# A change to a kernel

A Trainium2 kernel in raw Bass. Each change is traced through the code before it is run; then its result is given, and at the end why.

## The inputs

From the reference program:

~~~python
kernel_name = 'mk_xattn_ffn_d4_seqx_r4_2f8135'
~~~

The reference program's inputs, by name, type and shape:

~~~text
x: float32 [8, 112, 512]
ctx_2048: float32 [8, 375, 512]
mask_BxSx4224_bf0: bool [8, 112, 1056]
L0_xattn_wq: float32 [512, 512]
L0_xattn_wk: float32 [512, 512]
L0_xattn_wv: float32 [512, 512]
L0_xattn_wo: float32 [512, 512]
L0_ffn_w_gate: float32 [2048, 512]
L0_ffn_w_up: float32 [2048, 512]
L0_ffn_w_down: float32 [512, 2048]
L1_xattn_wq: float32 [512, 2048]
L1_xattn_wk: float32 [512, 512]
L1_xattn_wv: float32 [512, 512]
L1_xattn_wo: float32 [2048, 512]
L1_xattn_wk_ctx: float32 [512, 512]
L1_xattn_wv_ctx: float32 [512, 512]
L1_xattn_q_norm_w: float32 [128]
L1_xattn_k_norm_w: float32 [128]
L1_ffn_w_gate: float32 [2048, 512]
L1_ffn_w_up: float32 [2048, 512]
L1_ffn_w_down: float32 [512, 2048]
L2_xattn_Wq: float32 [512, 512]
L2_xattn_Wg: float32 [512, 512]
L2_xattn_bg: float32 [512]
L2_xattn_Wkv: float32 [1024, 512]
L2_xattn_Wo: float32 [512, 512]
L2_ffn_weight: float32 [512, 512]
L2_ffn_bias: float32 [512]
L3_xattn_wq: float32 [512, 512]
L3_xattn_bq: float32 [512]
L3_xattn_wkv: float32 [1024, 512]
L3_xattn_bkv: float32 [1024]
L3_xattn_wp: float32 [512, 512]
L3_xattn_bp: float32 [512]
L3_ffn_gate_cp: float32 [8134]
L3_ffn_up_cp: float32 [8134]
L3_ffn_down_cp: float32 [8134]
~~~

## The kernel

This version passes the check below. Parts that the changes do not touch are left out, as marked.

~~~python
from contextlib import ExitStack
import concourse.bass as bass
from concourse import mybir
F32 = mybir.dt.float32
BF16 = mybir.dt.bfloat16
ALU = mybir.AluOpType
ACT = mybir.ActivationFunctionType
AX = mybir.AxisListType.X
RADD = bass.bass_isa.ReduceOp.add
P = 128
NB, T, D = 8, 112, 512
S, SP, NS = 375, 125, 3
KT = D // P
SK = S + T
F = 2048
FT, FC = F // P, F // 512
HD, NH, NG = 128, 16, 4
HW = 32
MAGIC = 12582912.0
LN_EPS = 1e-5
NCTRL = int(F * D / 128.9)
WF = KT * F
# ... lines 23 to 29 stand in the diff
        self.count, self.before, last = {}, {}, {}
        for i in range(tiles + max(lag for _, lag in order)):
# ... lines 32 to 38 stand in the diff
        eng.wait_ge(self.sem_drained, self.count[b, n])
    def wait_free(self, eng, b, n):
        if self.before[b, n] is not None:
            eng.wait_ge(self.sem_drained, self.before[b, n])
class Chain:
    def __init__(self, sem):
        self.eng, self.sem, self.n = None, sem, 0
    def on(self, eng):
        self.eng = eng
        return self
    def __call__(self, ins):
        self.n += 1
        ins.then_inc(self.sem, 1)
        self.eng.wait_ge(self.sem, self.n)
class Area:
    def __init__(self, region, at=0):
        self.region, self.at = region, at
    def get(self, n, /, rows=P, dt=F32, **dims):
        words = n if dt is F32 else (n + 1) // 2
        assert self.at + words <= self.region.shape[1], (self.at + words, self.region.shape)
        v = self.region[0:rows, self.at:self.at + words]
        self.at += words
        if dt is not F32:
            v = v.bitcast(dt)
        if dims:
            names = " ".join(dims)
            v = v.rearrange(f"p ({names}) -> p {names}", **dims)
        return v
def transposes(pe, pieces, idn):
    for dst, src in pieces:
        k = src.shape[0]
        ins = pe.transpose(dst, src, idn[0:k, 0:k])
    return ins
def product(pe, dst, pairs):
    for k, (lhs, rhs) in enumerate(pairs):
        ins = pe.matmul(dst, lhs, rhs, start=k == 0, stop=k == len(pairs) - 1)
    return ins
def build(nc, io, out, upto=8):
    with ExitStack() as ctx:
# ... lines 78 to 82 left out
        def sem(name):
            if name not in sems:
                sems[name] = ctx.enter_context(nc.semaphore(name))
            return sems[name]
        psum = ctx.enter_context(nc.psum_tensor("psum", [P, 8 * 512], F32))
        bank = [psum[:, i * 512:(i + 1) * 512] for i in range(8)]
        X = sb("X", [P, NB * D])
        R0 = sb("R0", [P, 24576])
        R1 = sb("R1", [P, 12288])
        WK = sb("WK", [P, 11264])
        small = sb("small", [P, 3200 // 4])
        xr = X[0:T, :].rearrange("p (b d) -> p b d", b=NB)
# ... lines 95 to 104 left out
        ws = sm.get(8)
        thr = sm.get(16, m=8, c=2)
        stats = sm.get(6)
        mv = sm.get(4, s=2, c=2)
        rv = sm.get(4, s=2, c=2)
        tok = sm.get(64)
# ... lines 111 to 116 left out
        d_w = dram("d_w", [6, P, WF], BF16)
        d_w2 = dram("d_w2", [P, KT * D])
        d_wi = dram("d_wi", [2, P, KT * D], BF16)
        d_ws = dram("d_ws", [2, T, D])
# ... lines 121 to 128 stand in the diff
            return rs
# ... lines 130 to 139 stand in the diff
        def context_stored(eng):
            for name, count in PROLOGUE_STORES[:5]:
                eng.wait_ge(sem(name), 16 * count)
        def prologue_stored(eng):
# ... lines 144 to 161 stand in the diff
            return dve.tensor_scalar(dst, x, mv[0:rows, k % 2, 0:1], rv[0:rows, k % 2, 1:2],
                                     ALU.subtract, ALU.mult)
        def add_to_x(dve, ring, b, scale=None, x=None):
            ring.wait_filled(dve, b, "y")
            x = xr[:, b, :] if x is None else x
            y = ring.bank["y"][0:x.shape[0], :]
            if scale is None:
                ins = dve.tensor_tensor(x, y, x, ALU.add)
            else:
                ins = dve.scalar_tensor_tensor(x, y, scale, x, ALU.mult, ALU.add)
            ins.then_inc(ring.sem_drained, 1)
        def iterations(lags, tiles=NB):
            for i in range(tiles + lags - 1):
                yield [i - lag if 0 <= i - lag < tiles else None for lag in range(lags)]
        def pieces(i):
            at = P * i
            while at < P * (i + 1):
                b = at // T
                z = min(P * (i + 1), T * (b + 1))
                yield b, slice(at - T * b, z - T * b), slice(at - P * i, z - P * i)
                at = z
# ... lines 183 to 196 left out
        def context_part():
# ... lines 198 to 221 left out
            def filled(eng):
                act_ring.wait_filled(eng, NB - 1, f"T_{NS - 1}")
                dve_ring.wait_filled(eng, NB - 1, "kv_1")
            def drained(eng):
                act_ring.wait_drained(eng, NB - 1, f"T_{NS - 1}")
                dve_ring.wait_drained(eng, NB - 1, "kv_1")
# ... lines 228 to 260 left out
            def pe(pe):
                for b in range(NB):
                    pe.wait_ge(sem(f"context_ctxT{b % 2}"), 16 * (b // 2 + 1))
                    for name in steps:
# ... lines 265 to 270 left out
                        ring = dve_ring if kind in ("k2", "v3", "kv") else act_ring
# ... lines 272 to 287 left out
                        else:
# ... lines 289 to 292 left out
                            for c in range(2):
                                cols = slice((2 * j + c) * P, (2 * j + c + 1) * P)
# ... lines 295 to 431 left out
        def weights_part():
# ... lines 433 to 539 left out
            def dve(dve):
                link = dve_chain.on(dve)
                for k in range(NGROUP):
# ... lines 543 to 547 left out
                    for j in range(4):
                        cols, t = slice(j * P, (j + 1) * P), 4 * g + j
# ... lines 550 to 552 left out
                    for j in range(4):
                        cols, t = slice(j * P, (j + 1) * P), 4 * g + j
# ... lines 555 to 599 left out
        def attention0(stage, n):
            W = Area(R1)
            wq, wk, wv, wo = (W.get(KT * D, kt=KT, e=D) for _ in range(4))
            A = Area(WK)
            xn = A.get(D, rows=T)
# ... lines 605 to 614 left out
            scale = float(D) ** -0.5
# ... lines 616 to 622 left out
            def sync(sp, batches):
                if 0 in batches:
                    x_ready(sp, n)
                for b in batches:
                    if b >= 2:
                        act_ring.wait_filled(sp, b - 2, "s")
                    sp.dma_start(ctxT[:, b % 2], io.ctxT[:, b]).then_inc(sem(f"{stage}_ctxT{b % 2}"), 16)
                    if b >= 2:
                        dve_ring.wait_filled(sp, b - 2, "o")
                    sp.dma_start(ctxV[:, b % 2], io.ctx[b].rearrange("(n p) d -> p n d", p=SP)
                                 ).then_inc(sem(f"{stage}_ctxV{b % 2}"), 16)
# ... lines 634 to 710 left out
            def dve(dve):
# ... lines 712 to 714 left out
                for b0, b1, b2 in iterations(3):
# ... lines 716 to 730 left out
                    if b0 is not None:
                        if b0:
                            act_ring.wait_filled(dve, b0 - 1, "xnT")
                        ln_apply(dve, n, b0, xn).then_inc(sem(f"{stage}_xn"), 1)
                        if b0 + 1 < NB:
                            ln_stats(dve, link, n, b0 + 1)
                    if b1 is not None:
                        act_ring.wait_filled(dve, b1, "s")
                        link(dve.tensor_reduce(nmax, act_ring.bank["s"][0:T, 0:SK], AX, ALU.max, negate=True))
                        dve.tensor_scalar(nmax, nmax, scale, None, ALU.mult).then_inc(sem(f"{stage}_max"), 1)
                    if b2 is not None:
                        add_to_x(dve, dve_ring, b2)
            def pool(pool):
                x_ready(pool, n)
                link = pool_chain.on(pool)
# ... lines 746 to 774 stand in the diff
            both = [g for c in range(FC) for g in ([gates[c], hT_g[c]] if hadamard else [gates[c], hiTs[c]])]
# ... lines 776 to 813 stand in the diff
                    if hadamard:
                        for c in range(FC):
                            if b2 is not None:
# ... lines 817 to 823 stand in the diff
                            if b3 is not None:
                                quantize_down(pe, b3, c)
                    if b0 is not None:
# ... lines 827 to 846 stand in the diff
                            act_ring.wait_filled(act, b1, f"g{c}")
                            act.wait_ge(sem(f"{stage}_scales"), b1 + 1)
# ... lines 849 to 863 stand in the diff
                    if hadamard:
                        for c in range(FC):
                            if b2 is not None:
# ... lines 867 to 873 stand in the diff
                                drain_bf16(b3, f"hi{c}", hiT[:, 4 * c:4 * c + 4, :])
                    if b0 is not None:
                        drain_bf16(b0, "xiT", xiT)
# ... lines 877 to 898 stand in the diff
                        act_ring.wait_filled(dve, b - 1, "xiT")
                    dve.tensor_scalar(xi, xn, -MAGIC, 127.0, ALU.add, ALU.min).then_inc(sem(f"{stage}_xi"), 1)
                def quantize_h(b, src):
                    s = b % 2
                    dve.wait_ge(sem(f"{stage}_scales"), b + 1)
                    link(dve.tensor_scalar(hm, hm, ch[:, b % 3:b % 3 + 1], 1e-5, ALU.mult, ALU.max))
# ... lines 905 to 921 stand in the diff
                        for c in range(FC):
                            piece = h[:, c * 512:(c + 1) * 512]
                            act_ring.wait_drained(dve, b1, f"g{c}")
# ... lines 925 to 938 stand in the diff
                                link(dve.tensor_reduce(hmax[:, c:c + 1], piece, AX, ALU.max,
                                                       apply_absolute_value=True))
                        if not hadamard:
# ... lines 942 to 966 stand in the diff
            kT = R.get(NG * S, g=NG, k=S)
            kTn = R.get(2 * NG * T, s=2, g=NG, t=T)
            later = R.get(T, rows=T, dt=BF16)
            W = Area(R0, 12288)
            wo = W.get(WF, ft=FT, e=D)
            wk, wv = W.get(KT * D, kt=KT, e=D), W.get(KT * D, kt=KT, e=D)
            A = Area(WK)
            xn = A.get(D, rows=T)
# ... lines 975 to 1004 left out
            for g, h in slots:
# ... lines 1006 to 1019 left out
                if h == 2:
# ... lines 1021 to 1025 left out
                    if g == 3:
                        fill(act_order, act_banks, "kT", 0, 3)
                        fill(act_order, act_banks, "vn", 0, 2)
# ... lines 1029 to 1032 left out
                    b, j = group(0, g, -1)
                    fill(act_order, act_banks, f"oT{j}", b, 3)
            for i in range(NB + 2):
                for name, lag in rotations:
                    if 0 <= i - lag < NB:
# ... lines 1038 to 1044 stand in the diff
                for a in range(4):
                    sp.dma_start(wo[:, 4 * a:4 * a + 4, :], io.wo1[:, 4 * a:4 * a + 4, :]
                                 ).then_inc(sem(f"{stage}_weights"), 16)
                sp.dma_start(wk, io.wk1).then_inc(sem(f"{stage}_weights"), 16)
                sp.dma_start(wv, io.wv1).then_inc(sem(f"{stage}_weights"), 16)
            def sync(sp, load_next):
                x_ready(sp, n)
                for dst, src in ((cos, io.cos), (sin, io.sin), (r1[:, 0, 0:T], io.causal)):
                    sp.dma_start(dst, src).then_inc(sem(f"{stage}_tables"), 16)
                sp.dma_start(cq, io.qnw.to_broadcast([T, P])).then_inc(sem(f"{stage}_tables"), 16)
                sp.dma_start(ck, io.knw_row.to_broadcast([T, P])).then_inc(sem(f"{stage}_tables"), 16)
                for b in range(NB):
                    if b == 2:
                        load_next(sp)
                    for g in range(NG):
                        cols, k = slice(g * HD, (g + 1) * HD), NG * b + g
                        if b:
                            act_ring.wait_filled(sp, b - 1, f"s{4 * g + 3}")
                            sp.wait_ge(sem(f"{stage}_ctxK"), 16 * k)
                        sp.dma_start(kT[:, g, :], d_k1[:, b, g * S:(g + 1) * S]).then_inc(sem(f"{stage}_ctxK"), 16)
                        if b:
                            dve_ring.wait_filled(sp, b - 1, f"o{g}")
                            sp.wait_ge(sem(f"{stage}_ctxV"), 16 * k)
                        sp.dma_start(ctxV[:, :, cols], d_v1[:, b].rearrange("p (n e) -> p n e", n=NS)[:, :, cols]
                                     ).then_inc(sem(f"{stage}_ctxV"), 16)
            def context_at(b, g):
                return 16 * (NG * b + g + 1) if b else 16 * NG
            def pe(pe):
# ... lines 1073 to 1094 left out
                for i in range(NB + 2):
                    for g, h in slots:
# ... lines 1097 to 1141 left out
                        if live((b, j)):
                            m, cols = j // 4, slice(j // 4 * HD, (j // 4 + 1) * HD)
# ... lines 1144 to 1189 left out
                                act.copy(vnew[:, i % 2, :], act_ring.bank["vn"][0:T, :]).then_inc(act_ring.sem_drained, 1)
# ... lines 1191 to 1193 left out
            def dve(dve):
# ... lines 1195 to 1228 left out
                for i in range(NB + 2):
                    for g, h in slots:
# ... lines 1231 to 1259 left out
                        if live((i, 0)):
                            if (g, h) == (0, 3):
                                ln_stats(dve, link, n, i)
                            if (g, h) == (1, 0):
                                if i:
                                    act_ring.wait_filled(dve, i - 1, "xnT")
                                ln_apply(dve, n, i, xn).then_inc(sem(f"{stage}_xn"), 1)
# ... lines 1267 to 1276 left out
            def pool(pool):
# ... lines 1278 to 1283 left out
                for i in range(NB + 2):
                    for g in range(NG):
                        b, j = group(i, g, 2)
                        if live((b, j)):
                            norms(turn[b, f"q{j}"], rq[:, (NG * b + j) % 3, :], float(HD) ** -0.5)
                        if g == 0 and live((i, 0)):
# ... lines 1290 to 1296 stand in the diff
            A = Area(WK)
            xn = A.get(D, rows=T)
            xnT = A.get(KT * T, kt=KT, t=T)
            low, ex = A.get(D, rows=T), A.get(D, rows=T)
# ... lines 1301 to 1313 left out
            def load(sp):
                for w, src in ((wq, io.wq2), (wg, io.wg2), (wo, io.wo2)):
                    sp.dma_start(w, src).then_inc(sem(f"{stage}_weights"), 16)
            def sync(sp):
                x_ready(sp, n)
                sp.dma_start(bg, io.bg2.to_broadcast([T, D])).then_inc(sem(f"{stage}_bias"), 16)
                for b in range(NB):
                    if b >= 2:
                        dve_ring.wait_filled(sp, b - 2, "a1")
                    sp.dma_start(kv[:, b % 2], d_kv2[:, b].rearrange("p (c e) -> p c e", c=KT)
                                 ).then_inc(sem(f"{stage}_kv{b % 2}"), 16)
            def pe(pe):
                x_ready(pe, n)
                pe.wait_ge(sem(f"{stage}_weights"), 48)
                for b0, b1, b2, b3 in iterations(4):
# ... lines 1329 to 1351 left out
                    if b3 is not None:
                        pe.wait_ge(sem(f"{stage}_o"), b3 + 1)
                        act_ring.wait_free(pe, b3, "oT")
# ... lines 1355 to 1361 left out
                    if b3 is not None:
                        act_ring.wait_drained(pe, b3, "oT")
                        dve_ring.wait_free(pe, b3, "y")
# ... lines 1365 to 1441 left out
        def ternary_layer(stage, n):
            w = Area(R1, 6144).get(KT * D, kt=KT, e=D)
            A = Area(WK)
            xn = A.get(D, rows=T)
# ... lines 1446 to 1450 left out
            def load(sp):
                sp.dma_start(w.rearrange("p a b -> p (a b)"), d_w2).then_inc(sem(f"{stage}_weights"), 16)
            def sync(sp):
                x_ready(sp, n)
                sp.dma_start(bias, io.bias2.to_broadcast([T, D])).then_inc(sem(f"{stage}_bias"), 16)
# ... lines 1456 to 1498 left out
        def attention3(stage, n):
            W = Area(R1, 8192)
# ... lines 1501 to 1550 left out
            def sync(sp, load_next):
                x_ready(sp, n)
                sp.dma_start(bq, io.bq3.to_broadcast([T, D])).then_inc(sem(f"{stage}_bias"), 16)
                sp.dma_start(bp, io.bp3.to_broadcast([T, D])).then_inc(sem(f"{stage}_bias"), 16)
                for b in range(NB):
                    if b >= 2:
                        s_ring.wait_filled(sp, b - 2, f"s{NH - 1}")
                    sp.dma_start(kT[:, b % 2], d_k3[:, b].rearrange("p (c k) -> p c k", c=KT)
                                 ).then_inc(sem(f"{stage}_ctxK{b % 2}"), 16)
                    if b >= 2:
                        o_ring.wait_filled(sp, b - 2, "o")
                    sp.dma_start(V[b % 2], d_v3[:, b].rearrange("p (n e) -> p n e", n=NS)
                                 ).then_inc(sem(f"{stage}_ctxV{b % 2}"), 16)
                    if 1 <= b <= 3:
                        load_next(sp, b - 1)
# ... lines 1566 to 1735 left out
        def spline_ffn(stage, n):
            W = Area(R0)
            wg, wu = (W.get(WF, kt=KT, f=F) for _ in range(2))
            wd = W.get(WF, ft=FT, e=D)
            xf = [Area(R1, at + D * k).get(D) for at, count in ((2 * NS * D + 2 * NH * T, 3), (11264, 2), (0, 2))
                  for k in range(count)]
            A = Area(WK)
            xn = A.get(D)
            xnT = A.get(KT * P, kt=KT, t=P)
            th = A.get(2 * 512, s=2, f=512)
            gc = A.get(2 * 512, s=2, f=512)
            h = A.get(F)
            hT = A.get(FT * P, ft=FT, t=P)
            order = [g for c in range(FC) for g in ((f"g{c}", 1), (f"h{c}", 2))]
# ... lines 1750 to 1753 left out
            arrived = []
            for i in range(NT):
                arrived.append(16 * len(list(pieces(i))) + (arrived[i - 2] if i >= 2 else 0))
            def load(sp, m):
                w = (wg, wu, wd)[m]
                sp.dma_start(w.rearrange("p a b -> p (a b)"), d_sp[m]).then_inc(sem(f"{stage}_weights"), 16)
            def sync(sp):
                for i in range(NT):
                    if i >= 2:
                        sp.wait_ge(sem(f"{stage}_x{i % 2}"), arrived[i - 2])
                    if i >= 5:
                        updates[n - 1].wait_drained(sp, NB - 2, "y")
                    for b, of, to in pieces(i):
                        updates[n - 1].wait_drained(sp, b, "y")
                        sp.dma_start(xf[i][to, :], xr[of, b, :]).then_inc(sem(f"{stage}_x{i % 2}"), 16)
                for i in range(NT):
                    dve_ring.wait_drained(sp, i, "y")
                    sp.dma_start(rows[P * i:P * (i + 1), :], xf[i]).then_inc(sem("stored"), 16)
                sp.wait_ge(sem("stored"), 16 * NT)
            def pe(pe):
                x_ready(pe, n)
                pe.wait_ge(sem(f"{stage}_weights"), 48)
                for b0, b1, b2 in iterations(3, NT):
                    for c in range(FC):
                        if b1 is not None:
                            act_ring.wait_drained(pe, b1, "xnT")
                            for w, ring, g in ((wg, act_ring, f"g{c}"), (wu, dve_ring, f"u{c}")):
                                ring.wait_free(pe, b1, g)
                                product(pe, ring.bank[g][:, :],
                                        [(xnT[:, kt, :], w[:, kt, c * 512:(c + 1) * 512]) for kt in range(KT)]
                                        ).then_inc(ring.sem_filled, 1)
                        if b2 is not None:
                            dve_ring.wait_drained(pe, b2, f"u{FC - 1}")
# ... lines 1787 to 1795 left out
                    if b2 is not None:
                        act_ring.wait_drained(pe, b2, f"h{FC - 1}")
# ... lines 1798 to 1800 left out
            def act(act):
# ... lines 1802 to 1806 left out
                for b0, b1, b2 in iterations(3, NT):
                    for c in range(FC):
                        if b1 is not None:
                            act_ring.wait_filled(act, b1, f"g{c}")
                            k = FC * b1 + c - 2
                            if k >= 0:
                                dve_ring.wait_drained(act, k // FC, f"u{k % FC}")
# ... lines 1814 to 1817 left out
                        if b2 is not None:
                            drain(b2, f"h{c}", hT[:, 4 * c:4 * c + 4, :])
                    if b0 is not None:
                        drain(b0, "xnT", xnT)
            def dve(dve):
                x_ready(dve, n)
                link = dve_chain.on(dve)
                def stats(i):
                    dve.wait_ge(sem(f"{stage}_x{i % 2}"), arrived[i])
                    ln_stats(dve, link, n, i, xf[i])
                stats(0)
                for b0, b1, b2 in iterations(3, NT):
                    if b0 is not None:
                        if b0:
                            act_ring.wait_filled(dve, b0 - 1, "xnT")
                        ln_apply(dve, n, b0, xn, xf[b0]).then_inc(sem(f"{stage}_xn"), 1)
                        if b0 + 1 < NT:
                            stats(b0 + 1)
                    if b1 is not None:
                        for c in range(FC):
                            piece = h[:, c * 512:(c + 1) * 512]
# ... lines 1839 to 1844 left out
                            dve.tensor_tensor(piece, dve_ring.bank[f"u{c}"][:, :], piece, ALU.mult
                                              ).then_inc(dve_ring.sem_drained, 1)
                    if b2 is not None:
                        add_to_x(dve, dve_ring, b2, 0.5, xf[b2])
            def pool(pool):
                x_ready(pool, n)
                link = pool_chain.on(pool)
                for b in range(NT):
                    ln_power(pool, link, n, b, P)
# ... lines 1854 to 1860 stand in the diff
        def _(sp):
            context["sync"](sp)
            weights["loads"](sp)
            sp.wait_ge(sem("k3_stored"), 16 * NB)
            for b in range(NB):
                sp.dma_start(xr[:, b, :], io.x[b]).then_inc(sem("x_loaded"), 16)
            stages[0]["sync"](sp, range(2))
            weights["stores"](sp)
# ... lines 1869 to 1881 stand in the diff
                stages[6]["sync"](sp, stages[7]["load"])
            if upto < 8:
                for b in range(NB):
                    updates[upto - 1].wait_drained(sp, b, "y")
                    sp.dma_start(out[b], xr[:, b, :]).then_inc(sem("stored"), 16)
                sp.wait_ge(sem("stored"), 16 * NB)
            else:
                stages[7]["sync"](sp)
        @block.tensor
        def _(pe):
# ... lines 1892 to 1897 left out
        def _(act):
# ... lines 1899 to 1903 left out
        def _(dve):
# ... lines 1905 to 1910 left out
        def _(pool):
# ... lines 1912 to 1915 left out
def spline_grid():
    import numpy as np
    step = (NCTRL - 1.0) / (F * D - 1.0)
# ... lines 1919 to 1921 left out
def spline_constants():
    import numpy as np
    first, g, step = spline_grid()
# ... lines 1925 to 1949 left out
def kernel(**inputs):
# ... lines 1951 to 1961 left out
    first, _, _ = spline_grid()
# ... lines 1963 to 2002 left out
~~~

## The check

Each version is built for the chip and then run in the instruction-level simulator with its race detector on. The run must end, and the outputs must be finite and agree with the reference within bounds. A version can fail by a data race, a semaphore race, a deadlock, NaN or inf, wrong values, a read of memory that it has not written, or a refusal by the build. The simulator fills memory that was never written with NaN and refuses most reads of bytes that still belong to an earlier tile.

## Change 1, to the kernel above

~~~diff
--- before.py
+++ after.py
@@ -23,7 +23,7 @@
 NT = NB * T // P
 KEYS = [(0, SP), (SP, SP), (2 * SP, SP), (S, T)]
 class Ring:
-    def __init__(self, filled, drained, banks, order, tiles=NB):
+    def __init__(self, filled, drained, banks, order, tiles=NB, base=0):
         self.sem_filled, self.sem_drained = filled, drained
         slot = {n: banks[j % len(banks)][0] for j, (n, _) in enumerate(order)}
         self.bank = {n: banks[j % len(banks)][1] for j, (n, _) in enumerate(order)}
@@ -32,7 +32,7 @@
             for n, lag in order:
                 if 0 <= i - lag < tiles:
                     self.before[i - lag, n] = last.get(slot[n])
-                    self.count[i - lag, n] = last[slot[n]] = len(self.count) + 1
+                    self.count[i - lag, n] = last[slot[n]] = base + len(self.count) + 1
     def wait_filled(self, eng, b, n):
         eng.wait_ge(self.sem_filled, self.count[b, n])
     def wait_drained(self, eng, b, n):
@@ -121,8 +121,11 @@
         d_sp = dram("d_sp", [3, P, WF])
         def rings(stage, a_banks, a_order, d_banks, d_order, o_banks=None, o_order=None, tiles=NB):
             def ring(tag, banks, order):
-                return Ring(sem(f"{stage}_{tag}_filled"), sem(f"{stage}_{tag}_drained"),
-                            [(i, bank[i]) for i in banks], order, tiles)
+                shared = tag if stage not in ("context", "att3b") else f"{stage}_{tag}"
+                r = Ring(sem(f"{shared}_filled"), sem(f"{shared}_drained"), [(i, bank[i]) for i in banks], order, tiles,
+                         rounds.get(shared, 0))
+                rounds[shared] = rounds.get(shared, 0) + len(r.count)
+                return r
             rs = [ring("act", a_banks, a_order), ring("dve", d_banks, d_order)]
             if o_order:
                 rs.append(ring("out", o_banks, o_order))
@@ -130,10 +133,14 @@
         PROLOGUE_STORES = [("k1_stored", NB), ("v1_stored", NB), ("kv2_stored", NB), ("k3_stored", NB),
                            ("v3_stored", NB), ("ternary_stored", 6), ("w2_stored", 1),
                            ("wi_stored", 2), ("wscale_stored", 2)] + [(f"spline_stored{i}", 12) for i in range(4)]
+        rounds = {}
         dve_chain, pool_chain = Chain(sem("dve_step")), Chain(sem("pool_step"))
         updates = []
+        TILES = [NB, NT, NB, NT, NB, NB, NB, NT]
         def x_ready(eng, n):
-            if n:
+            if n in (2, 4):
+                eng.wait_ge(sem(f"{'ffn0' if n == 2 else 'ffn1'}_back"), 16 * sum(len(list(pieces(i))) for i in range(NT)))
+            elif n:
                 updates[n - 1].wait_drained(eng, NB - 1, "y")
             else:
                 context_stored(eng)
@@ -144,18 +151,18 @@
             for name, count in PROLOGUE_STORES:
                 eng.wait_ge(sem(name), 16 * count)
         def ln_stats(dve, link, n, b, x=None):
-            k, x = NB * n + b, xr[:, b, :] if x is None else x
+            k, x = sum(TILES[:n]) + b, xr[:, b, :] if x is None else x
             rows = x.shape[0]
             link(dve.bn_stats(stats[0:rows, :], x))
             dve.bn_aggr(mv[0:rows, k % 2, :], stats[0:rows, :]).then_inc(sem("variance"), 1)
         def ln_power(pool, link, n, b, rows=T):
-            k = NB * n + b
+            k = sum(TILES[:n]) + b
             pool.wait_ge(sem("variance"), k + 1)
             link(pool.tensor_scalar(rv[0:rows, k % 2, 0:1], mv[0:rows, k % 2, 1:2], 1.0, LN_EPS, ALU.mult, ALU.add))
             pool.tensor_tensor(rv[0:rows, k % 2, 1:2], rv[0:rows, k % 2, 0:1], neghalf[0:rows, 0:1],
                                ALU.pow).then_inc(sem("rstd"), 1)
         def ln_apply(dve, n, b, dst, x=None):
-            k, x = NB * n + b, xr[:, b, :] if x is None else x
+            k, x = sum(TILES[:n]) + b, xr[:, b, :] if x is None else x
             rows = x.shape[0]
             dve.wait_ge(sem("rstd"), k + 1)
             dve.wait_ge(sem("variance"), k + 1)
@@ -746,29 +753,33 @@
                 for b in range(NB):
                     ln_power(pool, link, n, b)
             return dict(load=load_weights, sync=sync, pe=pe, act=act, dve=dve, pool=pool)
-        def ternary_ffn(stage, n, m0, qb, silu, hadamard):
+        def ternary_ffn(stage, n, m0, qb, silu, hadamard, last_values=None):
             W = Area(R0)
             wg, wu = (W.get(WF, dt=BF16, kt=KT, f=F) for _ in range(2))
             wd = W.get(WF, dt=BF16, ft=FT, e=D)
             A = Area(WK)
-            xn = A.get(D, rows=T)
-            xi = A.get(D, rows=T, dt=BF16)
-            xiT = A.get(KT * T, dt=BF16, kt=KT, t=T)
-            th = A.get(2 * 512, rows=T, s=2, f=512)
-            gc = A.get(2 * 512, rows=T, s=2, f=512) if silu else None
-            h = A.get(F, rows=T)
-            hi = A.get(F, rows=T, dt=BF16)
-            hiT = A.get(FT * T, dt=BF16, ft=FT, t=T)
+            xn = A.get(D)
+            xi = A.get(D, dt=BF16)
+            xiT = A.get(KT * P, dt=BF16, kt=KT, t=P)
+            th = A.get(2 * 512, s=2, f=512)
+            h = A.get(F)
+            hi = A.get(F, dt=BF16)
+            hiT = A.get(FT * P, dt=BF16, ft=FT, t=P)
             if hadamard:
                 R = Area(R1, 11264)
                 had = R.get(P)
-                hT = A.get(FT * T, ft=FT, t=T)
+                hT = A.get(FT * P, ft=FT, t=P)
                 fw = Area(R0, 12288)
-                w0, w1 = fw.get(F, rows=T), fw.get(F, rows=T)
-            amax, cx, rx = tok[0:T, 0:2], tok[0:T, 2:6], tok[0:T, 6:7]
-            half, ch, chr_, hmax = tok[0:T, 7:9], tok[0:T, 9:12], tok[0:T, 12:13], tok[0:T, 13:17]
-            hm, rh, ysc = tok[0:T, 17:18], tok[0:T, 18:19], tok[0:T, 20:22]
+                w0, w1 = fw.get(F), fw.get(F)
+            amax, cx, rx = tok[:, 0:2], tok[:, 2:6], tok[:, 6:7]
+            half, ch, chr_, hmax = tok[:, 7:9], tok[:, 9:12], tok[:, 12:13], tok[:, 13:17]
+            hm, rh, ysc = tok[:, 17:18], tok[:, 18:19], tok[:, 20:22]
             H = 1 if hadamard else 0
+            xf = ([Area(R0, 21504 + D * k).get(D) for k in range(6)] if hadamard else
+                  [Area(R1, 8192 + D * k).get(D) for k in range(6)]) + [Area(R1, 11648).get(D)]
+            arrived = []
+            for i in range(NT):
+                arrived.append(16 * len(list(pieces(i))) + (arrived[i - 2] if i >= 2 else 0))
             hT_g = [(f"h{c}", 2) for c in range(FC)] if hadamard else []
             gates = [(f"g{c}", 1) for c in range(FC)]
             hiTs = [(f"hi{c}", 2 + H) for c in range(FC)]
@@ -776,38 +787,64 @@
             if hadamard:
                 both += [(f"w{c}", 2) for c in range(FC)] + hiTs
             act_ring, dve_ring = rings(stage, range(5), both + [("xiT", 0)],
-                                       range(5, 8), [(f"u{c}", 1) for c in range(FC)] + [("y", 2 + H)])
-            updates.append(dve_ring)
+                                       range(5, 8), [(f"u{c}", 1) for c in range(FC)] + [("y", 2 + H)], tiles=NT)
+            updates.append(None)
+            DVE_COLS, POOL_COLS = slice(0, 80), slice(80, P)
+            def butterflies(eng, link, cols):
+                src, dst = w0, w1
+                for k in range(4):
+                    a, o = (v.rearrange("p (g two c q) -> p g two c q", two=2, c=1 << k, q=P)[:, :, :, :, cols]
+                            for v in (src, dst))
+                    eng.tensor_tensor(o[:, :, 0], a[:, :, 0], a[:, :, 1], ALU.add)
+                    ins = eng.tensor_tensor(o[:, :, 1], a[:, :, 0], a[:, :, 1], ALU.subtract)
+                    if k < 3:
+                        link(ins)
+                    src, dst = dst, src
+                return ins
             def load(sp):
                 for m, w in enumerate((wg, wu, wd)):
                     v = w.rearrange("p a b -> p (a b)")
                     sp.dma_start(v, d_w[m0 + m]).then_inc(sem(f"{stage}_weights"), 16)
                 if hadamard:
                     sp.dma_start(had, io.hadamard).then_inc(sem(f"{stage}_weights"), 16)
+            def sync(sp):
+                if hadamard:
+                    last_values(sp)
+                for i in range(NT):
+                    if i >= 2:
+                        sp.wait_ge(sem(f"{stage}_x{i % 2}"), arrived[i - 2])
+                    for b, of, to in pieces(i):
+                        updates[n - 1].wait_drained(sp, b, "y")
+                        sp.dma_start(xf[i][to, :], xr[of, b, :]).then_inc(sem(f"{stage}_x{i % 2}"), 16)
+            def back(sp):
+                for i in range(NT):
+                    dve_ring.wait_drained(sp, i, "y")
+                    for b, of, to in pieces(i):
+                        sp.dma_start(xr[of, b, :], xf[i][to, :]).then_inc(sem(f"{stage}_back"), 16)
             def quantize_down(pe, b, c):
                 pe.wait_ge(sem(f"{stage}_hi"), b + 1)
                 act_ring.wait_free(pe, b, f"hi{c}")
                 dst = act_ring.bank[f"hi{c}"][:, :].bitcast(BF16)
-                transposes(pe, [(dst[:, j * T:(j + 1) * T], hi[:, (4 * c + j) * P:(4 * c + j + 1) * P])
+                transposes(pe, [(dst[:, j * P:(j + 1) * P], hi[:, (4 * c + j) * P:(4 * c + j + 1) * P])
                                 for j in range(4)], identb).then_inc(act_ring.sem_filled, 1)
             def pe(pe):
                 x_ready(pe, n)
                 pe.wait_ge(sem(f"{stage}_weights"), 16 * (3 + H))
-                for bs in iterations(3 + H):
+                for bs in iterations(3 + H, NT):
                     b0, b1, b2, b3 = bs[0], bs[1], bs[2], bs[2 + H]
                     for c in range(FC):
                         if b1 is not None:
                             act_ring.wait_drained(pe, b1, "xiT")
                             for w, ring, g in ((wg, act_ring, f"g{c}"), (wu, dve_ring, f"u{c}")):
                                 ring.wait_free(pe, b1, g)
-                                product(pe, ring.bank[g][0:T, :],
+                                product(pe, ring.bank[g][:, :],
                                         [(xiT[:, kt, :], w[:, kt, c * 512:(c + 1) * 512]) for kt in range(KT)]
                                         ).then_inc(ring.sem_filled, 1)
                         if hadamard and b2 is not None:
                             dve_ring.wait_drained(pe, b2, f"u{FC - 1}")
                             act_ring.wait_free(pe, b2, f"h{c}")
                             dst = act_ring.bank[f"h{c}"]
-                            transposes(pe, [(dst[:, j * T:(j + 1) * T], h[:, (4 * c + j) * P:(4 * c + j + 1) * P])
+                            transposes(pe, [(dst[:, j * P:(j + 1) * P], h[:, (4 * c + j) * P:(4 * c + j + 1) * P])
                                             for j in range(4)], ident).then_inc(act_ring.sem_filled, 1)
                         if not hadamard and b3 is not None:
                             quantize_down(pe, b3, c)
@@ -817,7 +854,7 @@
                                 act_ring.wait_drained(pe, b2, f"h{c}")
                                 act_ring.wait_free(pe, b2, f"w{c}")
                                 for j in range(4):
-                                    ins = product(pe, act_ring.bank[f"w{c}"][0:T, j * P:(j + 1) * P],
+                                    ins = product(pe, act_ring.bank[f"w{c}"][:, j * P:(j + 1) * P],
                                                   [(hT[:, 4 * c + j, :], had)])
                                 ins.then_inc(act_ring.sem_filled, 1)
                         for c in range(FC):
@@ -827,20 +864,20 @@
                         pe.wait_ge(sem(f"{stage}_xi"), b0 + 1)
                         act_ring.wait_free(pe, b0, "xiT")
                         dst = act_ring.bank["xiT"][:, :].bitcast(BF16)
-                        transposes(pe, [(dst[:, kt * T:(kt + 1) * T], xi[:, kt * P:(kt + 1) * P])
+                        transposes(pe, [(dst[:, kt * P:(kt + 1) * P], xi[:, kt * P:(kt + 1) * P])
                                         for kt in range(KT)], identb).then_inc(act_ring.sem_filled, 1)
                     if b3 is not None:
                         act_ring.wait_drained(pe, b3, f"hi{FC - 1}")
                         dve_ring.wait_free(pe, b3, "y")
-                        product(pe, dve_ring.bank["y"][0:T, :], [(hiT[:, ft, :], wd[:, ft, :]) for ft in range(FT)]
+                        product(pe, dve_ring.bank["y"][:, :], [(hiT[:, ft, :], wd[:, ft, :]) for ft in range(FT)]
                                 ).then_inc(dve_ring.sem_filled, 1)
             def act(act):
                 x_ready(act, n)
                 def drain_bf16(b, g, dst):
                     act_ring.wait_filled(act, b, g)
-                    src = act_ring.bank[g][:, :].bitcast(BF16)[:, 0:4 * T].rearrange("p (j t) -> p j t", j=4)
+                    src = act_ring.bank[g][:, :].bitcast(BF16)[:, 0:4 * P].rearrange("p (j t) -> p j t", j=4)
                     act.copy(dst, src).then_inc(act_ring.sem_drained, 1)
-                for bs in iterations(3 + H):
+                for bs in iterations(3 + H, NT):
                     b0, b1, b2, b3 = bs[0], bs[1], bs[2], bs[2 + H]
                     for c in range(FC):
                         if b1 is not None:
@@ -849,15 +886,13 @@
                             k = FC * b1 + c - 2
                             if k >= 0:
                                 dve_ring.wait_drained(act, k // FC, f"u{k % FC}")
-                            src = act_ring.bank[f"g{c}"][0:T, :]
-                            if silu:
-                                act.copy(gc[:, c % 2, :], src)
-                            act.activation(th[:, c % 2, :], src, ACT.Tanh, scale=half[:, b1 % 2:b1 % 2 + 1]
-                                           ).then_inc(act_ring.sem_drained, 1)
+                            src = act_ring.bank[f"g{c}"][:, :]
+                            act.activation(th[:, c % 2, :], src, ACT.Silu if silu else ACT.Tanh,
+                                           scale=half[:, b1 % 2:b1 % 2 + 1]).then_inc(act_ring.sem_drained, 1)
                         if hadamard and b2 is not None:
                             act_ring.wait_filled(act, b2, f"h{c}")
                             act.copy(hT[:, 4 * c:4 * c + 4, :],
-                                     act_ring.bank[f"h{c}"][:, 0:4 * T].rearrange("p (j t) -> p j t", j=4)
+                                     act_ring.bank[f"h{c}"][:, :].rearrange("p (j t) -> p j t", j=4)
                                      ).then_inc(act_ring.sem_drained, 1)
                         if not hadamard and b3 is not None:
                             drain_bf16(b3, f"hi{c}", hiT[:, 4 * c:4 * c + 4, :])
@@ -867,7 +902,7 @@
                                 act_ring.wait_filled(act, b2, f"w{c}")
                                 if c == 0 and b2:
                                     act.wait_ge(sem(f"{stage}_hi"), b2)
-                                act.copy(w0[:, c * 512:(c + 1) * 512], act_ring.bank[f"w{c}"][0:T, :]
+                                act.copy(w0[:, c * 512:(c + 1) * 512], act_ring.bank[f"w{c}"][:, :]
                                          ).then_inc(act_ring.sem_drained, 1)
                         for c in range(FC):
                             if b3 is not None:
@@ -877,22 +912,24 @@
             def dve(dve):
                 x_ready(dve, n)
                 link = dve_chain.on(dve)
-                ln_stats(dve, link, n, 0)
+                def stats(i):
+                    dve.wait_ge(sem(f"{stage}_x{i % 2}"), arrived[i])
+                    ln_stats(dve, link, n, i, xf[i])
+                stats(0)
                 def quantize_x(b):
-                    link(ln_apply(dve, n, b, xn))
+                    link(ln_apply(dve, n, b, xn, xf[b]))
                     link(dve.tensor_reduce(amax[:, 0:1], xn, AX, ALU.max, apply_absolute_value=True))
                     s = b % 2
                     link(dve.tensor_scalar(cx[:, s:s + 1], amax[:, 0:1], 1e-5, 1.0 / qb, ALU.max, ALU.mult))
                     link(dve.reciprocal(rx, cx[:, s:s + 1]))
-                    link(dve.tensor_scalar(half[:, s:s + 1], cx[:, s:s + 1], ws[0:T, m0:m0 + 1], 0.5, ALU.mult, ALU.mult))
+                    link(dve.tensor_scalar(half[:, s:s + 1], cx[:, s:s + 1], ws[:, m0:m0 + 1], 1.0 if silu else 0.5,
+                                           ALU.mult, ALU.mult))
                     c3 = ch[:, b % 3:b % 3 + 1]
                     if silu:
-                        link(dve.scalar_tensor_tensor(chr_, cx[:, s:s + 1], half[:, s:s + 1],
-                                                      ws[0:T, m0 + 1:m0 + 2], ALU.mult, ALU.mult))
-                        dve.tensor_scalar(c3, chr_, float(F) ** -0.5, None, ALU.mult
-                                          ).then_inc(sem(f"{stage}_scales"), 1)
+                        dve.tensor_scalar(c3, cx[:, s:s + 1], ws[:, m0 + 1:m0 + 2], float(F) ** -0.5,
+                                          ALU.mult, ALU.mult).then_inc(sem(f"{stage}_scales"), 1)
                     else:
-                        dve.tensor_scalar(c3, cx[:, s:s + 1], ws[0:T, m0 + 1:m0 + 2], 0.5,
+                        dve.tensor_scalar(c3, cx[:, s:s + 1], ws[:, m0 + 1:m0 + 2], 0.5,
                                           ALU.mult, ALU.mult).then_inc(sem(f"{stage}_scales"), 1)
                     link(dve.tensor_scalar(xn, xn, rx, MAGIC, ALU.mult, ALU.add))
                     if b:
@@ -905,17 +942,17 @@
                     link(dve.tensor_scalar(hm, hm, 1.0 / qb, None, ALU.mult))
                     link(dve.reciprocal(rh, hm))
                     link(dve.tensor_scalar(rh, rh, ch[:, b % 3:b % 3 + 1], None, ALU.mult))
-                    link(dve.tensor_scalar(ysc[:, s:s + 1], hm, ws[0:T, m0 + 2:m0 + 3], None, ALU.mult))
+                    link(dve.tensor_scalar(ysc[:, s:s + 1], hm, ws[:, m0 + 2:m0 + 3], None, ALU.mult))
                     link(dve.tensor_scalar(src, src, rh, MAGIC, ALU.mult, ALU.add))
                     if b:
                         act_ring.wait_filled(dve, b - 1, f"hi{FC - 1}")
                     dve.tensor_scalar(hi, src, -MAGIC, 127.0, ALU.add, ALU.min).then_inc(sem(f"{stage}_hi"), 1)
-                for bs in iterations(3 + H):
+                for bs in iterations(3 + H, NT):
                     b0, b1, b2, b3 = bs[0], bs[1], bs[2], bs[2 + H]
                     if b0 is not None:
                         quantize_x(b0)
-                        if b0 + 1 < NB:
-                            ln_stats(dve, link, n, b0 + 1)
+                        if b0 + 1 < NT:
+                            stats(b0 + 1)
                     if b1 is not None:
                         if b1 and not hadamard:
                             dve.wait_ge(sem(f"{stage}_hi"), b1)
@@ -925,14 +962,12 @@
                             if silu:
                                 if hadamard and b2 is not None:
                                     act_ring.wait_filled(dve, b2, f"h{c}")
-                                link(dve.scalar_tensor_tensor(piece, th[:, c % 2, :], 1.0, gc[:, c % 2, :],
-                                                              ALU.add, ALU.mult))
                                 dve_ring.wait_filled(dve, b1, f"u{c}")
-                                dve.tensor_tensor(piece, dve_ring.bank[f"u{c}"][0:T, :], piece, ALU.mult
+                                dve.tensor_tensor(piece, dve_ring.bank[f"u{c}"][:, :], th[:, c % 2, :], ALU.mult
                                                   ).then_inc(dve_ring.sem_drained, 1)
                             else:
                                 dve_ring.wait_filled(dve, b1, f"u{c}")
-                                dve.scalar_tensor_tensor(piece, th[:, c % 2, :], 1.0, dve_ring.bank[f"u{c}"][0:T, :],
+                                dve.scalar_tensor_tensor(piece, th[:, c % 2, :], 1.0, dve_ring.bank[f"u{c}"][:, :],
                                                          ALU.add, ALU.mult).then_inc(dve_ring.sem_drained, 1)
                             dve_ring.wait_drained(dve, b1, f"u{c}")
                             if not hadamard:
@@ -942,25 +977,24 @@
                             link(dve.tensor_reduce(hm, hmax, AX, ALU.max))
                             quantize_h(b1, h)
                     if hadamard and b2 is not None:
-                        src, dst = w0, w1
                         act_ring.wait_drained(dve, b2, f"w{FC - 1}")
-                        for k in range(4):
-                            step = P << k
-                            a = src.rearrange("p (g two s) -> p g two s", two=2, s=step)
-                            o = dst.rearrange("p (g two s) -> p g two s", two=2, s=step)
-                            dve.tensor_tensor(o[:, :, 0, :], a[:, :, 0, :], a[:, :, 1, :], ALU.add)
-                            link(dve.tensor_tensor(o[:, :, 1, :], a[:, :, 0, :], a[:, :, 1, :], ALU.subtract))
-                            src, dst = dst, src
-                        link(dve.tensor_reduce(hm, src, AX, ALU.max, apply_absolute_value=True))
-                        quantize_h(b2, src)
+                        link(butterflies(dve, link, DVE_COLS))
+                        dve.wait_ge(sem(f"{stage}_crossed"), b2 + 1)
+                        link(dve.tensor_reduce(hm, w0, AX, ALU.max, apply_absolute_value=True))
+                        quantize_h(b2, w0)
                     if b3 is not None:
-                        add_to_x(dve, dve_ring, b3, ysc[:, b3 % 2:b3 % 2 + 1])
+                        add_to_x(dve, dve_ring, b3, ysc[:, b3 % 2:b3 % 2 + 1], xf[b3])
             def pool(pool):
                 x_ready(pool, n)
                 link = pool_chain.on(pool)
-                for b in range(NB):
-                    ln_power(pool, link, n, b)
-            return dict(load=load, sync=lambda sp: None, pe=pe, act=act, dve=dve, pool=pool)
+                ln_power(pool, link, n, 0, P)
+                for b0, b1, b2 in iterations(3, NT):
+                    if b0 is not None and b0 + 1 < NT:
+                        ln_power(pool, link, n, b0 + 1, P)
+                    if hadamard and b2 is not None:
+                        act_ring.wait_drained(pool, b2, f"w{FC - 1}")
+                        butterflies(pool, link, POOL_COLS).then_inc(sem(f"{stage}_crossed"), 1)
+            return dict(load=load, sync=sync, back=back, pe=pe, act=act, dve=dve, pool=pool)
         def attention1(stage, n):
             R = Area(R1)
             wq = R.get(WF, kt=KT, f=F)
@@ -1038,7 +1072,8 @@
                         turn[i - lag, name] = len(turn)
             act_ring, dve_ring = rings(stage, act_banks, act_order, dve_banks, dve_order)
             updates.append(dve_ring)
-            def load_early(sp):
+            def load_early(sp, turn_over):
+                turn_over(sp)
                 updates[0].wait_drained(sp, NB - 1, "y")
                 for kt in range(KT):
                     sp.dma_start(wq[:, kt, :], io.wq1[:, kt, :]).then_inc(sem(f"{stage}_weights"), 16)
@@ -1290,7 +1325,7 @@
                             ln_power(pool, link, n, i)
                         if g == 2 and live((i, 0)):
                             norms(turn[i, "kn"], rk, 1.0)
-            return dict(load=load_early, sync=sync, pe=pe, act=act, dve=dve, pool=pool)
+            return dict(load=load_early, sync=sync, last_values=lambda sp: act_ring.wait_filled(sp, NB - 1, "vn"), pe=pe, act=act, dve=dve, pool=pool)
         def attention2(stage, n):
             W = Area(R1)
             wq, wg, wo = (W.get(KT * D, kt=KT, e=D) for _ in range(3))
@@ -1854,7 +1889,7 @@
             return dict(load=load, sync=sync, pe=pe, act=act, dve=dve, pool=pool)
         context, weights = context_part(), weights_part()
         stages = [attention0("att0", 0), ternary_ffn("ffn0", 1, 0, 127.0, False, False), attention1("att1", 2),
-                  ternary_ffn("ffn1", 3, 3, 128.0, True, True), attention2("att2", 4), ternary_layer("layer", 5),
+                  ternary_ffn("ffn1", 3, 3, 128.0, True, True, lambda sp: stages[2]["last_values"](sp)), attention2("att2", 4), ternary_layer("layer", 5),
                   attention3("att3", 6), spline_ffn("ffn3", 7)]
         block = ctx.enter_context(nc.Block())
         @block.sync
@@ -1869,13 +1904,17 @@
             prologue_stored(sp)
             stages[1]["load"](sp)
             stages[0]["sync"](sp, range(2, NB))
-            stages[2]["load"](sp)
+            stages[2]["load"](sp, stages[1]["sync"])
+            stages[1]["back"](sp)
             if upto > 2:
                 stages[2]["sync"](sp, stages[3]["load"])
             if upto > 3:
+                stages[3]["sync"](sp)
                 x_ready(sp, 3)
                 for n in (4, 5, 6):
                     stages[n]["load"](sp)
+            if upto > 3:
+                stages[3]["back"](sp)
             for n in range(4, min(upto, 6)):
                 stages[n]["sync"](sp)
             if upto > 6:
~~~

### Trace

1. The diff in order.
- `Ring` takes `base`, added to every count.
- `rings` names semaphores by tag alone (`act_filled`, `dve_drained`, ...) for every stage but "context" and "att3b", and accumulates `rounds`.
- `x_ready` waits on `ffn0_back` or `ffn1_back` for n = 2 and 4. LayerNorm indices use `sum(TILES[:n])`.
- `ternary_ffn` runs 7 tiles of 128 rows on copies `xf`, and gains `sync` and `back`.
- Gate: `ACT.Silu` replaces tanh with `gc`. New scales.
- Butterflies split: columns 0:80 on Vector, 80:128 on Pool, semaphore `ffn1_crossed`.
- attention1: `load_early` takes `turn_over`; it exports `last_values`. The sync block gains the `sync` and `back` calls.

2. Do the shared ring counts join up? A ring hands out `base + 1 .. base + len(count)`, and `rounds` adds `len(r.count)`. For ffn0, dve order u0..u3,y over 7 tiles is 35 fills, each with one `then_inc`, and 35 drains: four products plus `add_to_x` per tile. The act ring has g, hi, xiT: 9 × 7 = 63 both ways. For ffn1 act it is g, h, w, hi, xiT: 17 × 7 = 119. The stages list builds stages in execution order, so bases rise with time. `before` restarts at None, so bank reuse rests on `x_ready`.

3. Can a later stage increment a shared semaphore while an earlier one still owes? Leaving ffn1, the last `hi3` drain feeds the y product, then `add_to_x`, then `back`, then `x_ready(4)`. All act increments precede it. Stage 1 entry waits for attention0's last y. Whether `weights_part` calls `rings`, and which engine drains there, is in left-out lines, as are some attention drains; nothing printed shows a mismatch.

4. TILES: bases 0, 8, 15, 23, 30, 38, 46, 54. At n = 2, b = 0: k = 15, variance wait 16. Stages 0 and 1 supplied 8 + 7 = 15, so the first new aggregate makes 16. The old `NB * n` would have asked for 17; all three helpers changed together. Slot k % 2: k = 14 then 15, alternation kept. At stage 7, k = 54, with 54 before it. No miscount.

5. Pieces: tile 0 is b0 rows 0:112 and b1 0:16; tile 3 is b3 48:112 and b4 0:64; tile 6 is b6 96:112 and b7 0:112. Two each, 14 in all, so `x_ready` waits 224 and `back` gives 14 × 16 = 224. `arrived` = 32,32,64,64,96,96,128. Tile i's copy is issued only after `arrived[i - 2]`, so the full count on each parity semaphore belongs to known DMAs; the Trainium skill's DMA page warns of partial counts with two in flight, and this wait is for their full sum. `back` writes the same X bytes only after tile i's y, which needed the load.

6. Space for ffn0 `xf`: R1 8192..11264 and 11648..12160, within 12288. attention0's four matrices end at 4 × 2048 = 8192. attention1's early `wq` is 0..8192, so it can load while `xf` lives. Its `kT` starts at 8192, but is written in `sync` after `x_ready(sp, n)`, which is after 224 on `ffn0_back`, full completion of the reads.

7. Space for ffn1 `xf`: R0 21504..24576. attention1 has wo 12288..20480, wk ..22528, wv ..24576. Does the first copy run over live wk/wv? `last_values` waits for the fill of (7, "vn"), the last wv product; `kn` feeds the earlier norm and `kT`, and matmuls complete in program order. The product lines are left out, but names and order support it. Butterflies: w0, w1 at 12288..16384, written after `x_ready(act, 3)`. xf[6] at R1 11648 clears `had` (11264..11392). Stage 6's load starts at 8192; the spline's tiles at 11264 need attention3 to stay below, so it ends by there.

8. WK: 512 + 256 + 256 + 1024 + 2048 + 1024 + 1024 = 6144, plus hT 2048 = 8192 of 11264 words. PSUM: fp32 transposes 4 × 128 = 512 columns, one bank; bf16 half a bank. Legal.

9. Butterflies: k = 0 gives g = 8, c = 1; k = 3 gives g = 1, c = 8. The old step `P << k` equals c × q, and every pair shares q, so the column split closes on itself. Buffers: w0→w1→w0→w1→w0; four passes end in w0, which the reduce reads. Slices are partition plus three dims, in SBUF, legal for Pool.

10. Pool ordering: `wait_drained(pool, b2, w3)` orders it behind all four ACT copies. Between passes `link(ins)` waits on the subtract; each Q7 core works in order, so the add before it is done too. The last subtract increments `crossed`; Vector waits b2 + 1 before the reduce. ACT's next w0 write waits `hi` at b2, behind the reduce and thus behind Pool.

11. Deadlock? Pool trip i: power(i+1), then butterflies(i−2). Vector trip i: `stats(i + 1)` before waiting `crossed`. Trip 2: power 3 needs variance from trip 2's stats, issued first; then tile 0 crosses. The last Pool trip is 8 (tile 6), Vector's matching trip is 8. No cycle. SP: turn_over needs only attention0 progress; ffn0 weights were issued earlier; attention1's sync issues ffn1's weights before ffn1 starts; stage 3 `back` comes after loads needing only x_ready(3).

12. Gate value: old h = g(1 + tanh(sg/2))·u with c3 carrying s/2. New h = silu(s·g)·u with `half` = s and c3 = cx·ws·F^-0.5. Equal. `th` slot reuse still waits on u two back; `gc` goes with its only reader. The removed link ordered only the in-place product; h's overwrite keeps `wait_filled(dve, b2, h{c})`. The Trainium skill's ScalarE page lists Silu; the operand kinds equal tanh's.

13. Rows 112..127: `tok`, `mv`, `rv`, `xn` are written at 128 rows here; `neghalf` was read at 128 by the spline. `ternary_ffn` read `ws` only to T before. Its writer is left out; the code imports a cross-partition add, and the weights are 128-partition tiles, so a full column is plausible but unseen.

14. Host side: `updates` holds None at 1 and 3. At `upto=8` the uses are `updates[0]`, `[2]`, `[n-1]` for n = 1, 3, 7, and x_ready with 2 and 4 diverted. None is not touched at `upto=8`.

15. Weighing: no printed line yields a fault. The riskiest new access is `xf` over wk/wv, closed by `last_values`; the split butterflies are closed by `crossed`. Residual doubt sits on `ws` rows, unseen drains on shared semaphores, and Silu. The forecast is a pass.

Verdict before the run: it passes the check (chance of passing: 71 in 100).

### Result

The version passed the check. It also gave the right result on a Trainium2 chip.

## Why change 1 passed

A near version deadlocked:

~~~text
DeadlockException: Deadlock detected!
simulate(): machine quiescent with 27 timeline(s) still parked — deadlock:
  core 0 I-12304: parked on SemWait { wait: SyncWait { sync_type: semaphore, id: 109, ant_name: Some("dve_drained"), wait_mode: sem_ge_imm, wait_value: Some(240), wait_reg: None }, receive_overhead_ns: 8 }
  core 0 I-16840: parked on SemWait { wait: SyncWait { sync_type: semaphore, id: 226, ant_name: Some("rstd"), wait_mode: sem_ge_imm, wait_value: Some(26), wait_reg: None }, receive_overhead_ns: 11 }
[cut]
~~~

From that version to this one:

~~~diff
--- before.py
+++ after.py
@@ -988,9 +988,10 @@
                 x_ready(pool, n)
                 link = pool_chain.on(pool)
-                for b in range(NT + H):
-                    if b < NT:
-                        ln_power(pool, link, n, b, P)
-                    if hadamard and b >= 1:
-                        act_ring.wait_drained(pool, b - 1, f"w{FC - 1}")
+                ln_power(pool, link, n, 0, P)
+                for b0, b1, b2 in iterations(3, NT):
+                    if b0 is not None and b0 + 1 < NT:
+                        ln_power(pool, link, n, b0 + 1, P)
+                    if hadamard and b2 is not None:
+                        act_ring.wait_drained(pool, b2, f"w{FC - 1}")
                         butterflies(pool, link, POOL_COLS).then_inc(sem(f"{stage}_crossed"), 1)
             return dict(load=load, sync=sync, back=back, pe=pe, act=act, dve=dve, pool=pool)
~~~

The fragile place is the Pool queue in ffn1, which now runs both `ln_power` and its share of the butterflies in program order.

The near version looped `for b in range(NT + H)` and waited at b = 1 for tile 0's `w3` drain before `ln_power` for tile 2. ffn1's index base is 8 + 7 + 8 = 23, so `ln_apply` for tile 2 has k = 25 and waits `rstd` >= 26. That is the parked wait in the message.

Vector, stuck at the start of trip 2, never drains tile 1's `u` banks. The `u` ring has three banks, so PE stops in `ring.wait_free(pe, b1, g)` inside the `c` loop that precedes the `w` products of tile 0. `w3` is never filled, and Pool waits for ever. The `dve_drained` 240 wait is likely the PE or ACT end of this cycle; the ring base is not printed, so the number does not name it.

This version issues `ln_power(pool, link, n, b0 + 1, P)` before the butterflies of b2. Pool trip 1 supplies 26 with no `w` wait before it, and trip 2 supplies tile 3 before tile 0's butterflies. The deciding rule, no needed increment behind a wait that depends on it, comes from the code's waits; the parked `rstd` 26 wait agrees with it, while Pool's own wait is not among the printed lines of the message.

The trace in hindsight. Step 11 decided it: "power 3 needs variance from trip 2's stats, issued first; then tile 0 crosses". It ruled out the cycle by pairing Pool and Vector trips, but did not name the tighter pair, `rstd` 26 from Pool trip 1, nor PE's place between the `u` drains and `w3`.

Steps 3, 7 and 13 rested partly on left-out lines: drains in `weights_part` and the attentions, the `vn` product and attention3's extent, and the writer of `ws`. The results in simulator and on chip settle that none of these fails the tested run.

To carry over. When work that waits on a late pipeline stage is added to an in-order engine queue that also feeds an early stage, run the first trips and check that each early result is issued before any wait whose release needs it, following the chain through every engine and the bank reuse.
